# A change to a kernel

A Trainium2 kernel in raw Bass. Each change is traced through the code before it is run; then its result is given, and at the end why.

## The inputs

From the reference program:

~~~python
kernel_name = 'mk_decoder_postln_d2_seqx_r8_f597c8'
~~~

The reference program's inputs, by name, type and shape:

~~~text
x: float32 [32, 128, 128]
ctx_1024: float32 [32, 128, 128]
L0_attn_Wq: float32 [128, 2048]
L0_attn_Wk: float32 [128, 2048]
L0_attn_Wv: float32 [128, 2048]
L0_attn_Wo: float32 [2048, 128]
L0_attn_omega: float32 [16, 32]
L0_attn_mu_raw: float32 [16]
L0_attn_sigma_raw: float32 [16]
L0_attn_eta_raw: float32 [16]
L0_attn_gamma_raw: float32 [16]
L0_attn_tau: float32 [16]
L0_attn_nu_raw: float32 [16]
L0_xattn_igate_w: float32 [8, 384]
L0_xattn_igate_b: float32 [8]
L0_xattn_fgate_w: float32 [8, 384]
L0_xattn_fgate_b: float32 [8]
L0_xattn_ln_scale: float32 [128]
L0_ffn_gate_w: float32 [128, 8]
L0_ffn_gate_b: float32 [8]
L0_ffn_sh_w1: float32 [128, 512]
L0_ffn_sh_b1: float32 [512]
L0_ffn_sh_w2: float32 [512, 128]
L0_ffn_sh_b2: float32 [128]
L0_ffn_ew1: float32 [8, 128, 512]
L0_ffn_eb1: float32 [8, 512]
L0_ffn_ew2: float32 [8, 512, 128]
L0_ffn_eb2: float32 [8, 128]
L1_attn_Wqt: float32 [128, 32]
L1_attn_Wkt: float32 [128, 32]
L1_attn_Wqs: float32 [128, 96]
L1_attn_Wks: float32 [128, 96]
L1_attn_Wv: float32 [128, 128]
L1_attn_Wout: float32 [128, 128]
L1_attn_bout: float32 [128]
L1_attn_w_sigma: float32 [1]
L1_xattn_W: float32 [128, 256]
L1_xattn_b: float32 [128]
L1_ffn_gate_w: float32 [8, 128]
L1_ffn_lb_bias: float32 [8]
L1_ffn_expert_gate_w: float32 [8, 64, 128]
L1_ffn_expert_up_w: float32 [8, 64, 128]
L1_ffn_expert_down_w: float32 [8, 128, 64]
L1_ffn_shared_gate_w: float32 [128, 128]
L1_ffn_shared_up_w: float32 [128, 128]
L1_ffn_shared_down_w: float32 [128, 128]
~~~

## The kernel

This version passes the check below. Parts that the changes do not touch are left out, as marked.

~~~python
import math
from contextlib import ExitStack
import concourse.bass as bass
from concourse import mybir
B, N, D = 32, 128, 128
GB = 4
G = B // GB
W = GB * N
H0, DH0 = 16, 64
H1, DH1 = 8, 16
E0, I0 = 8, 512
CH = I0 // 128
E0S = E0 + 1
H2, DH2 = 16, 8
H2T = H2 // 4
E1, I1 = 8, 64
PAIRS = E1 * I1 // 128
BLK = PAIRS + 1
NEG = -1.0e30
LNS = 6
def decoder(nc, a, out, x5_scratch, x5T_scratch):
    fp32 = mybir.dt.float32
    ALU = mybir.AluOpType
    ACT = mybir.ActivationFunctionType
    X = mybir.AxisListType.X
    with ExitStack() as ctx:
        def sb(name, *shape):
            return ctx.enter_context(nc.sbuf_tensor(name, list(shape), fp32))
        def sem(name):
            return ctx.enter_context(nc.semaphore(name))
        bank = [ctx.enter_context(nc.psum_tensor(f"bank{i}", [128, W], fp32)) for i in range(8)]
        def rows(ap, d=D):
            return ap[:, 0:GB * d].rearrange("p (b d) -> p b d", b=GB)
        work = sb("work", 128, 24 * W)
        wk = [work[:, i * W:(i + 1) * W] for i in range(24)]
        streamed = ("x_row", "x_T", "ctx_row", "ctx_T")
        phase2 = ("w_g1", "w_u1", "w_d1", "sel2")
        res = {name: sb("sb_" + name, *a[name].shape) for name in a
               if name not in streamed + phase2 + ("dist", "tramp", "wvT0", "wo0")}
        res["dist"], res["tramp"] = wk[0][:, 0:N], wk[0][:, N:2 * N]
        res["wvT0"], res["wo0"] = (work[:, i * W:(i + 4) * W].rearrange("p (h d) -> p h d", h=H0) for i in (4, 8))
        late, at = {}, 10 * W
        for name in phase2:
            shape = a[name].shape
            size = shape[1] * shape[2]
            late[name] = work[0:shape[0], at:at + size].rearrange("p (k n) -> p k n", k=shape[1])
            at += size
        ident, dist, mask_ij, mask_ji, tramp, cols = (res[k] for k in
# ... lines 49 to 53 left out
        cosT, sinT, dec, dec_inv, wgt, bias_t = (sb(n, 128, H0, N) for n in
                                                 ("cosT", "sinT", "dec", "dec_inv", "wgt", "bias_t"))
        vo = sb("vo", 128, H0, D)
        par = res["par"]
        p_abs = sb("p_abs", 128, 4 * H0)
        p_sp = sb("p_sp", 128, 4 * H0)
        p_sig = sb("p_sig", 128, H0 + 1)
        p_col = sb("p_col", 128, 6, H0)
        q_scale = sb("q_scale", 128, 1)
        x_row, x_T, ctx_T = sb("x_row", 128, GB, D), sb("x_T", 128, W), sb("ctx_T", 128, W)
        v1 = sb("v1", 128, GB, H1, DH1 + 1)
        act_row = [sb(f"act_row{i}", 128, GB, D) for i in range(2)]
        act_T = sb("act_T", 128, W)
        resid = rows(wk[21])
# ... lines 68 to 73 left out
        gate = [wk[6 + i][0:8, :] for i in range(6)] + [sb("gate_ones", 8, W)]
# ... lines 75 to 81 left out
        csum, cbc = sb("csum", 128, GB), rows(wk[11])
        sel = sb("sel", 128, GB, E1)
        logit1, sel1 = sb("logit1", 128, G, GB, E1), sb("sel1", 128, G, GB, E1)
        router_sum = sb("router_sum", 128, 2, E1)
        wmean = sb("wmean", 8, 4)
        selT = wk[7][0:8, :]
        loaded, tables, par_a, par_v = sem("loaded"), sem("tables"), sem("par_a"), sem("par_v")
        in_x, in_ctx = sem("in_x"), sem("in_ctx")
        chain_v, chain_a = sem("chain_v"), sem("chain_a")
        q_proj, k_proj, v_proj = sem("q_proj"), sem("k_proj"), sem("v_proj")
        q_parts, k_parts, qk_rot = sem("q_parts"), sem("k_parts"), sem("qk_rot")
        squares, norms, norms_sb, diag_done = sem("squares"), sem("norms"), sem("norms_sb"), sem("diag_done")
        v_sb, score, maha, log_done = sem("v_sb"), sem("score"), sem("maha"), sem("log_done")
# ... lines 95 to 101 left out
        gate_max, gate_tot = sem("gate_max"), sem("gate_tot")
        mx_bc, arg_done, dmat, ctx_masked, qk1, c_done, num = (sem(n) for n in (
            "mx_bc", "arg_done", "dmat", "ctx_masked", "qk1", "c_done", "num"))
# ... lines 105 to 107 left out
        qkv2, q2_sb, kv2_sb, k2_masked, s2, z2, p2, pT2, pT2_sb, o2 = (sem(n) for n in (
            "qkv2", "q2_sb", "kv2_sb", "k2_masked", "s2", "z2", "p2", "pT2", "pT2_sb", "o2"))
# ... lines 110 to 112 left out
        tot, sums_done, in2, selT_ps, selT_sb = (sem(n) for n in ("tot", "sums_done", "in2", "selT_ps", "selT_sb"))
        gup, silu, h_done, y4, f_stats, f_rstd, f_out, out_done = (sem(n) for n in (
            "gup", "silu", "h_done", "y4", "f_stats", "f_rstd", "f_out", "out_done"))
        block = ctx.enter_context(nc.Block())
        @block.sync
        def _(sp):
            for name in res:
                sp.dma_start(res[name][:], a[name]).then_inc(loaded, 16)
            sp.sem_inc(stored, 16)
            sp.sem_inc(out_done, 16)
            with sp.Fori(0, G) as g:
                def src(name):
                    v = a[name]
                    return v[bass.ds(g, 1)].rearrange("g p n -> (g p) n")
                sp.wait_ge(stored, g * 32 + 16)
                sp.wait_ge(ln_out, g * LNS + 1)
                sp.dma_start(ctx_T[:], src("ctx_T")).then_inc(in_ctx, 16)
                sp.dma_start(wk[23][:], src("ctx_row")).then_inc(in_ctx, 16)
                sp.wait_ge(act_T_sb, g * 5 + 5)
                sp.dma_start(x5_scratch[bass.ds(g, 1)].rearrange("g p n -> (g p) n"),
                             act_row[0][:].rearrange("p b d -> p (b d)")).then_inc(stored, 16)
                sp.dma_start(x5T_scratch[bass.ds(g, 1)].rearrange("g p n -> (g p) n"),
                             act_T[:]).then_inc(stored, 16)
            sp.wait_ge(stored, G * 32 + 16)
            sp.wait_ge(f_out, 1)
            for name in phase2:
                sp.dma_start(late[name], a[name]).then_inc(in2, 16)
            with sp.Fori(0, G) as g:
                sp.wait_ge(f_out, g + 1)
                sp.wait_ge(out_done, g * 16 + 16)
                sp.dma_start(x_row[:].rearrange("p b d -> p (b d)"),
                             x5_scratch[bass.ds(g, 1)].rearrange("g p n -> (g p) n")).then_inc(in2, 16)
                sp.dma_start(x_T[:], x5T_scratch[bass.ds(g, 1)].rearrange("g p n -> (g p) n")).then_inc(in2, 16)
                sp.wait_ge(f_out, g + 2)
                sp.dma_start(out[bass.ds(g, 1)].rearrange("g b t d -> t (g b) d"),
                             act_row[0][:]).then_inc(out_done, 16)
            sp.wait_ge(out_done, 16 * G + 16)
        @block.vector
        def _(dve):
            v = nc.vector
            count = [0]
            def link(ins):
                count[0] += 1
                ins.then_inc(chain_v, 1)
                dve.wait_ge(chain_v, count[0])
            def restart():
                dve.sem_clear(chain_v)
                count[0] = 0
            restart()
            dve.wait_ge(loaded, 16 * len(res))
            v.scalar_tensor_tensor(p_abs[:], par[:, 0:64], -1.0, par[:, 0:64], ALU.mult, ALU.min).then_inc(par_v, 1)
            dve.wait_ge(par_a, 1)
            link(v.scalar_tensor_tensor(p_sp[:], par[:, 0:64], 0.0, p_abs[:], ALU.max, ALU.add))
            dve.wait_ge(par_a, 2)
            link(v.tensor_scalar(p_sig[:], p_sig[:], 1.0, None, ALU.add))
            link(v.reciprocal(p_sig[:], p_sig[:]))
            sig, eta, gam, nu = (p_sp[:, 16 * i:16 * i + 16] for i in range(4))
            tau = par[:, 64:80]
            mu = p_sig[:, 0:H0]
            neg_mu, coef, amp, neg_amp, base, rmu = (p_col[:, i, :] for i in range(6))
            link(v.tensor_scalar(mu, mu, 1.0e-4, None, ALU.add))
            v.tensor_scalar(neg_mu, mu, -1.0, None, ALU.mult)
            link(v.reciprocal(rmu, mu))
            link(v.scalar_tensor_tensor(amp, sig, 0.5, rmu, ALU.mult, ALU.mult))
            v.tensor_scalar(neg_amp, amp, -1.0, None, ALU.mult)
            link(v.tensor_tensor(base, eta, gam, ALU.add))
# ... lines 179 to 186 left out
            C3 = 2 * math.pi - C1 - C2
            PI = 3.1415925
            ang, turns, red = dec, dec_inv, wgt
            for h in range(H0):
                last = v.tensor_scalar(ang[:, h], tramp[:], res["freq"][:, h:h + 1], None, ALU.mult)
            link(last)
            for shift, dst in ((0.0, sinT), (0.25, cosT)):
                link(v.tensor_scalar(turns[:], ang[:], 1 / (2 * math.pi), shift, ALU.mult, ALU.add))
                link(v.tensor_scalar(turns[:], turns[:], MAGIC, None, ALU.add))
                link(v.tensor_scalar(turns[:], turns[:], -MAGIC, None, ALU.add))
                if shift:
                    dve.wait_ge(par_a, 3)
                link(v.scalar_tensor_tensor(red[:], turns[:], -C1, ang[:], ALU.mult, ALU.add))
                link(v.scalar_tensor_tensor(red[:], turns[:], -C2, red[:], ALU.mult, ALU.add))
                link(v.scalar_tensor_tensor(red[:], turns[:], -C3, red[:], ALU.mult, ALU.add))
                if shift:
                    link(v.tensor_scalar(red[:], red[:], math.pi / 2, None, ALU.add))
                v.tensor_scalar(red[:], red[:], PI, -PI, ALU.min, ALU.max).then_inc(par_v, 1)
            dve.wait_ge(par_a, 4)
            link(v.tensor_scalar(sinT[:], sinT[:], sgn, None, ALU.mult))
            for h in range(H0):
                last = v.tensor_scalar(dec[:, h], dist[:], neg_mu[:, h:h + 1], -30.0, ALU.mult, ALU.max)
            last.then_inc(par_v, 1)
            dve.wait_ge(par_a, 5)
            v.reciprocal(dec_inv[:], dec[:])
            link(v.tensor_tensor(bias_t[:], dec[:], dec[:], ALU.mult))
            for h in range(H0):
                last = v.tensor_scalar(bias_t[:, h], bias_t[:, h], neg_amp[:, h:h + 1], base[:, h:h + 1],
                                       ALU.mult, ALU.add)
            link(last)
            for h in range(H0):
                last = v.tensor_scalar(wgt[:, h], bias_t[:, h], nu[:, h:h + 1], None, ALU.mult)
            link(last)
            link(v.reciprocal(wgt[:], wgt[:]))
            link(v.scalar_tensor_tensor(wgt[:], dec[:], -2.0, wgt[:], ALU.mult, ALU.mult))
            v.memset(v1[:], 1.0).then_inc(par_v, 1)
            dve.wait_ge(par_a, 6)
            mask_b = mask_ij[:].unsqueeze(1).broadcast_to([128, H0, N])
            v.tensor_tensor(res["gate_w"][:, 1], res["gate_w"][:, 1], res["gate_w"][:, 2], ALU.add)
            v.memset(v2[:], 1.0)
            v.memset(gate[6][:], 1.0).then_inc(ln_out, 1)
            v.scalar_tensor_tensor(bias_t[:], bias_t[:], -0.5 * DH0, mask_b, ALU.mult, ALU.add).then_inc(tables, 1)
            dve.wait_ge(tables, 1)
            def norm(g, i, src, dst, stats=ln_stats, rs=ln_rstd, per=LNS, done=None):
                for b in range(GB):
                    last = v.bn_stats(st[:, b, :], src[:, b])
                link(last)
                for b in range(GB):
                    last = v.bn_aggr(mv[:, b, :], st[:, b, :])
                last.then_inc(stats, 1)
                dve.wait_ge(rs, g * per + i + 1)
                for b in range(GB):
                    last = v.tensor_scalar(dst[:, b], src[:, b], mv[:, b, 0:1], rstd[:, b:b + 1],
                                           ALU.subtract, ALU.mult)
                last.then_inc(done, 1)
            def bc(m):
                return m.unsqueeze(2).broadcast_to([128, m.shape[1], 8])
            def top2(p, oh1, oh2, m1, m2, t, r):
                rk = rank.unsqueeze(1).broadcast_to([128, m1.shape[1], 8])
                for oh, m in ((oh1, m1), (oh2, m2)):
                    q = p if oh is oh1 else t
                    link(v.tensor_reduce(m, q, X, ALU.max))
                    link(v.tensor_tensor(oh, q, bc(m), ALU.is_equal))
                    link(v.tensor_tensor(oh, oh, rk, ALU.mult))
                    link(v.tensor_reduce(r, oh, X, ALU.max))
                    link(v.tensor_tensor(oh, rk, bc(r), ALU.is_equal))
                    if oh is oh1:
                        link(v.scalar_tensor_tensor(t, oh, -4.0, p, ALU.mult, ALU.add))
            with dve.Fori(0, G) as g:
# ... lines 256 to 258 left out
                for s in range(H0 + 5):
# ... lines 260 to 277 left out
                    if 0 <= h < H0:
                        M = rows(wk[(11, 21)[h % 2]])
# ... lines 280 to 284 left out
                        link(last)
                        v.scalar_tensor_tensor(M, M, 0.0, bc_h(wgt, h), ALU.min, ALU.mult).then_inc(maha, 1)
                    h = s - 3
                    if 0 <= h < H0:
# ... lines 289 to 303 left out
                link(v.tensor_scalar(logf[:], bank[0][32:40, :], b_f, None, ALU.add))
                v.scalar_tensor_tensor(nabs[:], logf[:], -1.0, logf[:], ALU.mult, ALU.min).then_inc(gate_v, 1)
                dve.wait_ge(gate_a, g + 1)
                link(v.scalar_tensor_tensor(logf[:], logf[:], 0.0, e_g[:], ALU.min, ALU.subtract))
# ... lines 308 to 311 left out
                v.scalar_tensor_tensor(a_g[:], bank[0][0:8, :], b_i, csum_f[:], ALU.add,
                                       ALU.subtract).then_inc(gate_rows, 1)
                dve.wait_ge(gate_rows, g + 1)
                for b in range(GB):
                    c = slice(b * N, b * N + N)
                    last = v.tensor_tensor_scan(m_g[:, c], one[:, c], a_g[:, c], -3.0e38, ALU.mult, ALU.max)
                last.then_inc(gate_max, 1)
                dve.wait_ge(gate_max, g + 1)
                v.tensor_tensor(csum_f[:], csum_f[:], m_g[:], ALU.add).then_inc(gate_tot, 1)
                dve.wait_ge(gate_aT, g + 1)
                link(v.tensor_copy(aT[:].rearrange("p b h -> p (b h)"), bank[2][:, 0:GB * H1]))
                for s in range(H1 + 1):
                    if s < H1:
                        dve.wait_ge(mx_bc, g * H1 + s + 1)
                        if s >= 2:
                            dve.wait_ge(c_done, g * H1 + s - 1)
# ... lines 328 to 370 left out
                link(v.tensor_reduce(m1, pr, X, ALU.max))
                v.tensor_tensor(t, pr, bc(m1), ALU.subtract).then_inc(rt_v, 1)
                dve.wait_ge(rt_a, g + 1)
                link(v.tensor_reduce(ssum, ex, X, ALU.add))
# ... lines 375 to 399 left out
                        for b in range(GB):
                            last = v.scalar_tensor_tensor(acc[:, b], y[:, b], wexp[:, b, e - 1:e], acc[:, b],
                                                          ALU.mult, ALU.add)
                        last.then_inc(moe_acc, 1)
                    dve.wait_ge(moe_acc, g * E0S + e + 1)
                norm(g, 3, resid, act_row[0], done=ln_out)
                dve.wait_ge(qkv2, g + 1)
                v.tensor_scalar(wk[0][:], bank[0][:], q_scale[:], None, ALU.mult).then_inc(q2_sb, 1)
                for s in range(H2):
                    dve.wait_ge(s2, g * H2 + s + 1)
                    S = rows(bank[4 + s % 2])
                    link(v.tensor_reduce(negmax[:, s % 2, :], S, X, ALU.max, negate=True))
                    if s >= 3:
                        dve.wait_ge(pT2, g * H2 + s - 2)
                    v.tensor_tensor(rows(wk[4 + s % 3]), S, negmax[:, s % 2, :].unsqueeze(2)
                                    .broadcast_to([128, GB, N]), ALU.add).then_inc(z2, 1)
                dve.wait_ge(o2, g * H2 + H2)
                ov = [bank[6 + i][:, 0:2 * H2 * (DH2 + 1)].rearrange("p (b h d) -> p b h d", b=2, h=H2)
# ... lines 418 to 483 left out
        def _(act):
            count = [0]
            def link(ins):
                count[0] += 1
                ins.then_inc(chain_a, 1)
                act.wait_ge(chain_a, count[0])
            def restart():
                act.sem_clear(chain_a)
                count[0] = 0
            def fn(o, i, f, **k):
                return nc.scalar.activation(o, i, f, **k)
            restart()
            act.preload_act_table_set("natural_log_exp_and_others")
            act.wait_ge(par_v, 1)
            link(fn(p_abs[:], p_abs[:], ACT.Exp))
            fn(p_abs[:], p_abs[:], ACT.Ln, bias=1.0).then_inc(par_a, 1)
            fn(p_sig[:], par[:, 80:97], ACT.Exp, scale=-1.0).then_inc(par_a, 1)
            for i, dst in enumerate((sinT, cosT)):
                act.wait_ge(par_v, 2 + i)
                fn(dst[:], wgt[:], ACT.Sin).then_inc(par_a, 1)
            act.preload_act_table_set("natural_log_exp_and_others")
            for c in range(4):
                act.wait_ge(fold, c + 1)
                fn(vo[:, 4 * c:4 * c + 4].rearrange("p h d -> p (h d)"), bank[c][:], ACT.Copy).then_inc(fold_sb, 1)
            act.wait_ge(par_v, 4)
            fn(dec[:], dec[:], ACT.Exp).then_inc(par_a, 1)
            act.wait_ge(par_v, 5)
            fn(bias_t[:], bias_t[:], ACT.Ln).then_inc(par_a, 1)
            def norm(g, i, stats=ln_stats, rs=ln_rstd, per=LNS):
                act.wait_ge(stats, g * per + i + 1)
                link(fn(ln_t[:], mv[:, :, 1], ACT.Ln, bias=res["cols"][:, 5:6]))
                fn(rstd[:], ln_t[:], ACT.Exp, scale=-0.5).then_inc(rs, 1)
            def to_T(g, i, src_bank):
                act.wait_ge(act_tr, g * 5 + i + 1)
                fn(act_T[:], src_bank[:], ACT.Copy).then_inc(act_T_sb, 1)
            with act.Fori(0, G) as g:
                restart()
                for s in range(H0 + 7):
                    h = s - 4
                    if 0 <= h < H0:
# ... lines 524 to 526 left out
                        P = rows(wk[13 + h % 3])
# ... lines 528 to 553 left out
                    if 0 <= h < H0:
                        act.wait_ge(maha, g * H0 + h + 1)
                        fn(wk[(11, 21)[h % 2]][:], wk[(11, 21)[h % 2]][:], ACT.Ln, bias=1.0).then_inc(log_done, 1)
                norm(g, 0)
                to_T(g, 0, bank[4])
                act.wait_ge(gate_v, g + 1)
                link(fn(gate[1][:], gate[0][:], ACT.Exp))
                fn(gate[1][:], gate[1][:], ACT.Ln, bias=res["cols"][0:8, 6:7]).then_inc(gate_a, 1)
                for h in range(H1):
                    act.wait_ge(arg_done, g * H1 + h + 1)
                    fn(wk[h % 2][:], wk[h % 2][:], ACT.Exp).then_inc(dmat, 1)
                act.wait_ge(gate_T, g + 1)
                fn(eM[:].rearrange("p b h -> p (b h)"), bank[0][:, 0:GB * H1], ACT.Exp, scale=-1.0).then_inc(gate_eM, 1)
                norm(g, 1)
                norm(g, 2)
                to_T(g, 1, bank[6])
                act.wait_ge(rt_v, g + 1)
                fn(rt[4][:], rt[3][:], ACT.Exp).then_inc(rt_a, 1)
                for e in range(E0S):
                    for c in range(CH):
                        act.wait_ge(up, g * E0S * CH + e * CH + c + 1)
                        if e >= 2:
                            act.wait_ge(down, g * E0S + e - 1)
                        fn(wk[4 * (e % 2) + c][:], bank[c][:], ACT.Gelu_apprx_tanh,
                           bias=res["b_up"][:, e, c:c + 1]).then_inc(gelu, 1)
                act.preload_act_table_set("natural_log_exp_and_others")
                norm(g, 3)
                to_T(g, 2, bank[6])
                act.wait_ge(qkv2, g + 1)
                fn(wk[1][:], bank[1][:], ACT.Copy).then_inc(kv2_sb, 1)
                fn(v2[:, :, :, 0:DH2], bank[2][:].rearrange("p (b h d) -> p b h d", b=GB, h=H2),
                   ACT.Copy).then_inc(kv2_sb, 1)
                for s in range(H2 + 2):
                    if s < H2:
                        act.wait_ge(z2, g * H2 + s + 1)
                        fn(wk[4 + s % 3][:], wk[4 + s % 3][:], ACT.Exp).then_inc(p2, 1)
                    h = s - 2
                    if h >= 0:
# ... lines 592 to 601 left out
            act.wait_ge(rl_v, G)
            fn(work[:, 0:B * E1], logit1[:].rearrange("p g b e -> p (g b e)"), ACT.Exp, scale=-1.0).then_inc(rl_a, 1)
            act.wait_ge(sums_done, 1)
            with act.Fori(0, G) as g:
# ... lines 606 to 611 left out
                    fn(wk[p % 2][:], bank[p % 2][:], ACT.Silu).then_inc(silu, 1)
                act.preload_act_table_set("natural_log_exp_and_others")
                norm(g, 0, f_stats, f_rstd, 1)
        @block.gpsimd
        def _(pool):
            q = nc.gpsimd
            pool.wait_ge(loaded, 16 * len(res))
            with pool.Fori(0, G) as g:
                for name, tile in (("x_T", x_T[:]), ("x_row", x_row[:].rearrange("p b d -> p (b d)"))):
                    q.dma_start(tile, a[name][bass.ds(g, 1)].rearrange("g p n -> (g p) n")).then_inc(in_x, 16)
                for s in range(H0 + 5):
                    if s < H0:
                        pool.wait_ge(q_parts, g * H0 + s + 1)
                        if s >= 2:
                            pool.wait_ge(score, g * H0 + s - 1)
                        q.tensor_tensor(wk[4 + s % 2][:], wk[0][:], wk[1][:], ALU.add).then_inc(qk_rot, 1)
                    h = s - 1
                    if 0 <= h < H0:
                        pool.wait_ge(norms_sb, g * H0 + h + 1)
                        if h >= 2:
                            pool.wait_ge(score, g * H0 + h - 1)
                        q.tensor_tensor(rows(wk[(22, 10)[h % 2]]), ident[:].unsqueeze(1).broadcast_to([128, GB, N]),
                                        nrm[:, h % 2, 0:4].unsqueeze(2).broadcast_to([128, GB, N]),
                                        ALU.mult).then_inc(diag_done, 1)
                    if s < H0:
                        pool.wait_ge(k_parts, g * H0 + s + 1)
                        q.tensor_tensor(wk[6 + s % 2][:], wk[2][:], wk[3][:], ALU.add).then_inc(qk_rot, 1)
                    h = s - 5
                    if 0 <= h < H0:
                        pool.wait_ge(sums_inv, g * H0 + h + 1)
                        P = rows(wk[13 + h % 3])
                        q.tensor_tensor(P, P, rsum[:, h % 2, :].unsqueeze(2).broadcast_to([128, GB, N]),
                                        ALU.mult).then_inc(prob, 1)
                pool.wait_ge(in_ctx, g * 32 + 32)
                for h in range(H1):
                    if h >= 2:
                        pool.wait_ge(qk1, g * H1 + h - 1)
                    q.tensor_tensor(wk[2 + h % 2][:], ctx_T[:], head_mask1[:, h:h + 1].broadcast_to([128, W]),
                                    ALU.mult).then_inc(ctx_masked, 1)
                pool.wait_ge(ln_out, g * LNS + 4)
                q.tensor_tensor(rows(wk[10]), act_row[1][:],
                                res["b_sh"][:].unsqueeze(1).broadcast_to([128, GB, D]), ALU.add).then_inc(xb_done, 1)
                pool.wait_ge(xb_done, g * 2 + 1)
                q.tensor_tensor(rows(wk[10]), rows(wk[10]), act_row[1][:], ALU.add).then_inc(xb_done, 1)
                for h in range(H2):
                    pool.wait_ge(kv2_sb, g * 2 + 1)
                    if h >= 2:
                        pool.wait_ge(s2, g * H2 + h - 1)
                    q.tensor_tensor(wk[2 + h % 2][:], wk[1][:], head_mask2[:, h:h + 1].broadcast_to([128, W]),
                                    ALU.mult).then_inc(k2_masked, 1)
        @block.tensor
        def _(pe):
            def mm(o, l, r, start=True, stop=True):
                return nc.tensor.matmul(o, l, r, start=start, stop=stop, skip_group_check=True)
            def transposes(dst, src, sem_out):
                for b in range(GB):
                    last = nc.tensor.transpose(rows(dst)[:, b], src[:, b], ident[:])
                last.then_inc(sem_out, 1)
            pe.wait_ge(loaded, 16 * len(res))
            for c in range(4):
                for h in range(4 * c, 4 * c + 4):
                    last = mm(rows(bank[c])[:, h % 4], res["wvT0"][:, h], res["wo0"][:, h], start=h % 4 == 0)
                last.then_inc(fold, 1)
            pe.wait_ge(fold_sb, 4)
            pe.wait_ge(tables, 1)
            with pe.Fori(0, G) as g:
                pe.wait_ge(in_x, g * 32 + 32)
                for s in range(H0 + 7):
# ... lines 680 to 687 left out
                    if 0 <= h < H0:
# ... lines 689 to 691 left out
                        S = bank[4 + h % 2]
# ... lines 693 to 732 left out
                pe.wait_ge(act_T_sb, g * 5 + 1)
                mm(bank[0][0:40, :], gw[:, 0], act_T[:], start=False).then_inc(gates, 1)
                def gate_columns(dst, src, sem_out):
                    for b in range(GB):
                        last = mm(dst[:, b * H1:b * H1 + H1], src[:, b * N:b * N + N], ident[0:8, 0:8], start=b == 0)
                    last.then_inc(sem_out, 1)
# ... lines 739 to 742 left out
                for s in range(H1 + 2):
                    if s < H1:
                        if s >= 2:
                            pe.wait_ge(arg_done, g * H1 + s - 1)
                        else:
                            pe.wait_ge(gate_max, g + 1)
                        mm(bank[4 + s % 2][:], res["sel8"][:, s], gate[5][:]).then_inc(mx_bc, 1)
                        pe.wait_ge(ctx_masked, g * H1 + s + 1)
                        if s >= 2:
                            pe.wait_ge(c_done, g * H1 + s - 1)
                        for b in range(GB):
                            last = mm(rows(bank[6 + s % 2])[:, b], rows(wk[2 + s % 2])[:, b], rows(act_T)[:, b],
                                      start=b == 0)
# ... lines 756 to 772 left out
                for s in range(E0S + 1):
                    if s < E0S:
                        for c in range(CH):
                            if s > 0:
                                pe.wait_ge(gelu, g * E0S * CH + (s - 1) * CH + c + 1)
                            mm(bank[c][:], res["w_up"][:, s, c * 128:c * 128 + 128], act_T[:]).then_inc(up, 1)
                    e = s - 1
                    if e >= 0:
# ... lines 781 to 796 left out
                            last = mm(rows(bank[7])[:, b], wexpT[:, b * N:b * N + N], res["b_down"][:],
                                      start=b == 0)
                        last.then_inc(rt_bias, 1)
                pe.wait_ge(ln_out, g * LNS + 5)
                transposes(bank[6], act_row[0], act_tr)
                pe.wait_ge(act_T_sb, g * 5 + 3)
                mm(bank[0][:], res["wq2"][:], act_T[:])
                mm(bank[1][:], res["wk2"][:], act_T[:])
                for b in range(GB):
                    last = mm(rows(bank[2])[:, b], rows(act_T)[:, b], res["wv2"][:], start=b == 0)
                last.then_inc(qkv2, 1)
                pe.wait_ge(q2_sb, g + 1)
                pe.wait_ge(kv2_sb, g * 2 + 2)
                ov = [bank[6 + i][:, 0:2 * H2 * (DH2 + 1)].rearrange("p (b h d) -> p b h d", b=2, h=H2)
                      for i in range(2)]
                for s in range(H2 + 3):
                    if s < H2:
                        pe.wait_ge(k2_masked, g * H2 + s + 1)
                        if s >= 2:
# ... lines 816 to 819 left out
                        last.then_inc(s2, 1)
                    h = s - 2
                    if 0 <= h < H2:
                        pe.wait_ge(p2, g * H2 + h + 1)
                        if h >= 2:
                            pe.wait_ge(pT2_sb, g * H2 + h - 1)
                        transposes(bank[2 + h % 2], rows(wk[4 + h % 3]), pT2)
                    h = s - 3
                    if h >= 0:
                        pe.wait_ge(pT2_sb, g * H2 + h + 1)
                        for b in range(GB):
                            last = mm(ov[b // 2][:, b % 2, h, :], rows(wk[7 + h % 2])[:, b], v2[:, b, h, :],
                                      start=h == 0 and b % 2 == 0)
# ... lines 833 to 857 left out
            with pe.Fori(0, G) as g:
# ... lines 859 to 861 left out
                last.then_inc(selT_ps, 1)
                pe.wait_ge(in2, g * 32 + 32 + 16 * len(phase2))
                for s in range(BLK + 1):
                    p = s
# ... lines 866 to 883 left out
def layouts(inp):
# ... lines 885 to 887 left out
    def row_groups(x):
        return c(x.reshape(G, GB, N, D).transpose(0, 2, 1, 3).reshape(G, N, W))
    def T_groups(x):
        return c(x.reshape(G, GB, N, D).transpose(0, 3, 1, 2).reshape(G, D, W))
    def tile(v):
        return c(np.tile(v.reshape(1, -1), (128, 1)))
    def heads(w, parts):
        r = w.reshape(D, 2, H0, DH0)
        return c(np.stack([r[:, p] for p in parts], 2).reshape(D, H0, len(parts) * DH0))
    def spread(i_gate, f_gate, shape):
        r = np.zeros((40,) + shape[1:], i_gate.dtype)
        r[0:8], r[32:40] = i_gate.reshape(shape), f_gate.reshape(shape)
        return r
    i = np.arange(128)
    f32 = np.float32
    cols = np.zeros((128, 40), f32)
# ... lines 904 to 910 left out
    a = dict(
# ... lines 912 to 914 left out
        dist=np.abs(i[:, None] - i).astype(f32),
        mask_ij=np.where(i[:, None] >= i, 0, NEG).astype(f32),
        mask_ji=np.where(i[:, None] <= i, 0, NEG).astype(f32),
        tramp=c(np.tile(i.astype(f32), (128, 1))),
        cols=cols,
        par=tile(np.concatenate([f["L0_attn_" + k] for k in
                                 ("sigma_raw", "eta_raw", "gamma_raw", "nu_raw", "tau", "mu_raw")]
                                + [f["L1_attn_w_sigma"]])),
        freq=c(np.tile(f["L0_attn_omega"].T, (4, 1))),
        wq0=heads(f["L0_attn_Wq"], (0, 1)), wk0=heads(f["L0_attn_Wk"], (0, 1)),
        wvT0=c(f["L0_attn_Wv"].T.reshape(2, H0, DH0, D).transpose(0, 2, 1, 3).reshape(128, H0, D)),
        wo0=c(f["L0_attn_Wo"].reshape(2, H0, DH0, D).transpose(0, 2, 1, 3).reshape(128, H0, D)),
        gate_w=spread(f["L0_xattn_igate_w"], f["L0_xattn_fgate_w"], (H1, 3, D)).transpose(2, 1, 0).copy(),
        gate_b=spread(f["L0_xattn_igate_b"], f["L0_xattn_fgate_b"], (H1, 1)),
        ln_scale=tile(f["L0_xattn_ln_scale"]),
        sel8=c(np.broadcast_to(-1.0 * (e[:, None] == e)[:, :, None], (8, 8, 128)).astype(f32)),
        gw0=c(f["L0_ffn_gate_w"]), gate_b0=tile(f["L0_ffn_gate_b"]),
        w_up=c(np.concatenate([f["L0_ffn_sh_w1"][None], f["L0_ffn_ew1"]]).transpose(1, 0, 2)),
        b_up=c(np.concatenate([f["L0_ffn_sh_b1"][None], f["L0_ffn_eb1"]]).reshape(E0S, CH, 128).transpose(2, 0, 1)),
        w_down=c(np.concatenate([f["L0_ffn_sh_w2"][None], f["L0_ffn_ew2"]])
                 .reshape(E0S, CH, 128, D).transpose(2, 0, 1, 3)),
        b_sh=tile(f["L0_ffn_sh_b2"]), b_down=c(f["L0_ffn_eb2"]),
        wq2=c(np.concatenate([f["L1_attn_Wqt"], f["L1_attn_Wqs"]], 1)),
        wk2=c(np.concatenate([f["L1_attn_Wkt"], f["L1_attn_Wks"]], 1)),
# ... lines 939 to 951 left out
def kernel(**inputs):
# ... lines 953 to 957 left out
    aps = {k: nc.dram_tensor("in_" + k, v.shape, fp32, kind="ExternalInput").ap() for k, v in arrays.items()}
    out = nc.dram_tensor("out", (B, N, D), fp32, kind="ExternalOutput").ap()
    x5 = nc.dram_tensor("x5_scratch", (G, 128, W), fp32, kind="Internal").ap()
    x5T = nc.dram_tensor("x5T_scratch", (G, 128, W), fp32, kind="Internal").ap()
# ... lines 962 to 965 left out
~~~

## The check

Each version is built for the chip and then run in the instruction-level simulator with its race detector on. The run must end, and the outputs must be finite and agree with the reference within bounds. A version can fail by a data race, a semaphore race, a deadlock, NaN or inf, wrong values, a read of memory that it has not written, or a refusal by the build. The simulator fills memory that was never written with NaN and refuses most reads of bytes that still belong to an earlier tile.

## Change 1, to the kernel above

~~~diff
--- before.py
+++ after.py
@@ -19,13 +19,13 @@
 NEG = -1.0e30
 LNS = 6
 def decoder(nc, a, out, x5_scratch, x5T_scratch):
-    fp32 = mybir.dt.float32
+    fp32, bf16 = mybir.dt.float32, mybir.dt.bfloat16
     ALU = mybir.AluOpType
     ACT = mybir.ActivationFunctionType
     X = mybir.AxisListType.X
     with ExitStack() as ctx:
-        def sb(name, *shape):
-            return ctx.enter_context(nc.sbuf_tensor(name, list(shape), fp32))
+        def sb(name, *shape, dtype=fp32):
+            return ctx.enter_context(nc.sbuf_tensor(name, list(shape), dtype))
         def sem(name):
             return ctx.enter_context(nc.semaphore(name))
         bank = [ctx.enter_context(nc.psum_tensor(f"bank{i}", [128, W], fp32)) for i in range(8)]
@@ -36,8 +36,12 @@
         streamed = ("x_row", "x_T", "ctx_row", "ctx_T")
         phase2 = ("w_g1", "w_u1", "w_d1", "sel2")
         res = {name: sb("sb_" + name, *a[name].shape) for name in a
-               if name not in streamed + phase2 + ("dist", "tramp", "wvT0", "wo0")}
+               if name not in streamed + phase2 + ("dist", "tramp", "wvT0", "wo0", "sel24")}
         res["dist"], res["tramp"] = wk[0][:, 0:N], wk[0][:, N:2 * N]
+        res["sel24"] = work[0:72, 2 * W:4 * W].rearrange("p (h n) -> p h n", h=H1)
+        for_tables = ("par", "cols", "tramp", "freq", "dist", "mask_ij")
+        rest = [name for name in res if name not in for_tables]
+        sel24, m_parts = sb("sel24", 72, H1, 128, dtype=bf16), sb("m_parts", 72, W, dtype=bf16)
         res["wvT0"], res["wo0"] = (work[:, i * W:(i + 4) * W].rearrange("p (h d) -> p h d", h=H0) for i in (4, 8))
         late, at = {}, 10 * W
         for name in phase2:
@@ -58,7 +62,7 @@
         p_abs = sb("p_abs", 128, 4 * H0)
         p_sp = sb("p_sp", 128, 4 * H0)
         p_sig = sb("p_sig", 128, H0 + 1)
-        p_col = sb("p_col", 128, 6, H0)
+        p_col = sb("p_col", 128, 7, H0)
         q_scale = sb("q_scale", 128, 1)
         x_row, x_T, ctx_T = sb("x_row", 128, GB, D), sb("x_T", 128, W), sb("ctx_T", 128, W)
         v1 = sb("v1", 128, GB, H1, DH1 + 1)
@@ -85,7 +89,8 @@
         router_sum = sb("router_sum", 128, 2, E1)
         wmean = sb("wmean", 8, 4)
         selT = wk[7][0:8, :]
-        loaded, tables, par_a, par_v = sem("loaded"), sem("tables"), sem("par_a"), sem("par_v")
+        loaded, loaded_first, tables, par_a, par_v = (sem(n) for n in (
+            "loaded", "loaded_first", "tables", "par_a", "par_v"))
         in_x, in_ctx = sem("in_x"), sem("in_ctx")
         chain_v, chain_a = sem("chain_v"), sem("chain_a")
         q_proj, k_proj, v_proj = sem("q_proj"), sem("k_proj"), sem("v_proj")
@@ -116,7 +121,9 @@
         block = ctx.enter_context(nc.Block())
         @block.sync
         def _(sp):
-            for name in res:
+            for name in for_tables:
+                sp.dma_start(res[name][:], a[name]).then_inc(loaded_first, 16)
+            for name in rest:
                 sp.dma_start(res[name][:], a[name]).then_inc(loaded, 16)
             sp.sem_inc(stored, 16)
             sp.sem_inc(out_done, 16)
@@ -159,7 +166,7 @@
                 dve.sem_clear(chain_v)
                 count[0] = 0
             restart()
-            dve.wait_ge(loaded, 16 * len(res))
+            dve.wait_ge(loaded_first, 16 * len(for_tables))
             v.scalar_tensor_tensor(p_abs[:], par[:, 0:64], -1.0, par[:, 0:64], ALU.mult, ALU.min).then_inc(par_v, 1)
             dve.wait_ge(par_a, 1)
             link(v.scalar_tensor_tensor(p_sp[:], par[:, 0:64], 0.0, p_abs[:], ALU.max, ALU.add))
@@ -169,7 +176,7 @@
             sig, eta, gam, nu = (p_sp[:, 16 * i:16 * i + 16] for i in range(4))
             tau = par[:, 64:80]
             mu = p_sig[:, 0:H0]
-            neg_mu, coef, amp, neg_amp, base, rmu = (p_col[:, i, :] for i in range(6))
+            neg_mu, coef, amp, neg_amp, base, rmu, rnu = (p_col[:, i, :] for i in range(7))
             link(v.tensor_scalar(mu, mu, 1.0e-4, None, ALU.add))
             v.tensor_scalar(neg_mu, mu, -1.0, None, ALU.mult)
             link(v.reciprocal(rmu, mu))
@@ -190,38 +197,38 @@
             for h in range(H0):
                 last = v.tensor_scalar(ang[:, h], tramp[:], res["freq"][:, h:h + 1], None, ALU.mult)
             link(last)
-            for shift, dst in ((0.0, sinT), (0.25, cosT)):
-                link(v.tensor_scalar(turns[:], ang[:], 1 / (2 * math.pi), shift, ALU.mult, ALU.add))
-                link(v.tensor_scalar(turns[:], turns[:], MAGIC, None, ALU.add))
-                link(v.tensor_scalar(turns[:], turns[:], -MAGIC, None, ALU.add))
-                if shift:
-                    dve.wait_ge(par_a, 3)
-                link(v.scalar_tensor_tensor(red[:], turns[:], -C1, ang[:], ALU.mult, ALU.add))
-                link(v.scalar_tensor_tensor(red[:], turns[:], -C2, red[:], ALU.mult, ALU.add))
-                link(v.scalar_tensor_tensor(red[:], turns[:], -C3, red[:], ALU.mult, ALU.add))
-                if shift:
-                    link(v.tensor_scalar(red[:], red[:], math.pi / 2, None, ALU.add))
-                v.tensor_scalar(red[:], red[:], PI, -PI, ALU.min, ALU.max).then_inc(par_v, 1)
+            link(v.tensor_scalar(turns[:], ang[:], 1 / (2 * math.pi), MAGIC, ALU.mult, ALU.add))
+            link(v.tensor_scalar(turns[:], turns[:], -MAGIC, None, ALU.add))
+            link(v.scalar_tensor_tensor(red[:], turns[:], -C1, ang[:], ALU.mult, ALU.add))
+            link(v.scalar_tensor_tensor(red[:], turns[:], -C2, red[:], ALU.mult, ALU.add))
+            link(v.scalar_tensor_tensor(red[:], turns[:], -C3, red[:], ALU.mult, ALU.add))
+            link(v.tensor_scalar(red[:], red[:], PI, -PI, ALU.min, ALU.max))
+            v.tensor_scalar(turns[:], red[:], math.pi / 2, -2 * math.pi, ALU.is_gt, ALU.mult).then_inc(par_v, 1)
+            dve.wait_ge(par_v, 2)
+            link(v.scalar_tensor_tensor(turns[:], red[:], math.pi / 2, turns[:], ALU.add, ALU.add))
+            v.tensor_scalar(turns[:], turns[:], PI, -PI, ALU.min, ALU.max).then_inc(par_v, 1)
             dve.wait_ge(par_a, 4)
             link(v.tensor_scalar(sinT[:], sinT[:], sgn, None, ALU.mult))
             for h in range(H0):
                 last = v.tensor_scalar(dec[:, h], dist[:], neg_mu[:, h:h + 1], -30.0, ALU.mult, ALU.max)
             last.then_inc(par_v, 1)
             dve.wait_ge(par_a, 5)
-            v.reciprocal(dec_inv[:], dec[:])
             link(v.tensor_tensor(bias_t[:], dec[:], dec[:], ALU.mult))
             for h in range(H0):
                 last = v.tensor_scalar(bias_t[:, h], bias_t[:, h], neg_amp[:, h:h + 1], base[:, h:h + 1],
                                        ALU.mult, ALU.add)
+            last.then_inc(par_v, 1)
+            link(v.reciprocal(rnu, nu))
+            link(v.tensor_scalar(rnu, rnu, -2.0, None, ALU.mult))
+            v.memset(v1[:], 1.0)
+            v.memset(m_parts[:], 0.0)
+            dve.wait_ge(par_a, 6)
+            for h in range(H0):
+                last = v.scalar_tensor_tensor(wgt[:, h], dec[:, h], rnu[:, h:h + 1], wgt[:, h], ALU.mult, ALU.mult)
             link(last)
-            for h in range(H0):
-                last = v.tensor_scalar(wgt[:, h], bias_t[:, h], nu[:, h:h + 1], None, ALU.mult)
-            link(last)
-            link(v.reciprocal(wgt[:], wgt[:]))
-            link(v.scalar_tensor_tensor(wgt[:], dec[:], -2.0, wgt[:], ALU.mult, ALU.mult))
-            v.memset(v1[:], 1.0).then_inc(par_v, 1)
-            dve.wait_ge(par_a, 6)
             mask_b = mask_ij[:].unsqueeze(1).broadcast_to([128, H0, N])
+            dve.wait_ge(loaded, 16 * len(rest))
+            v.tensor_copy(sel24[:], res["sel24"])
             v.tensor_tensor(res["gate_w"][:, 1], res["gate_w"][:, 1], res["gate_w"][:, 2], ALU.add)
             v.memset(v2[:], 1.0)
             v.memset(gate[6][:], 1.0).then_inc(ln_out, 1)
@@ -315,8 +322,11 @@
                 for b in range(GB):
                     c = slice(b * N, b * N + N)
                     last = v.tensor_tensor_scan(m_g[:, c], one[:, c], a_g[:, c], -3.0e38, ALU.mult, ALU.max)
-                last.then_inc(gate_max, 1)
-                dve.wait_ge(gate_max, g + 1)
+                link(last)
+                link(v.tensor_copy(m_parts[0:8, :], m_g[:]))
+                link(v.tensor_tensor(logf[:], m_g[:], m_parts[0:8, :], ALU.subtract))
+                link(v.tensor_copy(m_parts[32:40, :], logf[:]))
+                v.tensor_tensor(m_parts[64:72, :], logf[:], m_parts[32:40, :], ALU.subtract).then_inc(gate_max, 1)
                 v.tensor_tensor(csum_f[:], csum_f[:], m_g[:], ALU.add).then_inc(gate_tot, 1)
                 dve.wait_ge(gate_aT, g + 1)
                 link(v.tensor_copy(aT[:].rearrange("p b h -> p (b h)"), bank[2][:, 0:GB * H1]))
@@ -403,7 +413,7 @@
                         last.then_inc(moe_acc, 1)
                     dve.wait_ge(moe_acc, g * E0S + e + 1)
                 norm(g, 3, resid, act_row[0], done=ln_out)
-                dve.wait_ge(qkv2, g + 1)
+                dve.wait_ge(qkv2, g * 3 + 2)
                 v.tensor_scalar(wk[0][:], bank[0][:], q_scale[:], None, ALU.mult).then_inc(q2_sb, 1)
                 for s in range(H2):
                     dve.wait_ge(s2, g * H2 + s + 1)
@@ -498,17 +508,21 @@
             link(fn(p_abs[:], p_abs[:], ACT.Exp))
             fn(p_abs[:], p_abs[:], ACT.Ln, bias=1.0).then_inc(par_a, 1)
             fn(p_sig[:], par[:, 80:97], ACT.Exp, scale=-1.0).then_inc(par_a, 1)
-            for i, dst in enumerate((sinT, cosT)):
-                act.wait_ge(par_v, 2 + i)
-                fn(dst[:], wgt[:], ACT.Sin).then_inc(par_a, 1)
+            act.wait_ge(par_v, 2)
+            fn(sinT[:], wgt[:], ACT.Sin).then_inc(par_a, 1)
+            act.wait_ge(par_v, 3)
+            fn(cosT[:], dec_inv[:], ACT.Sin).then_inc(par_a, 1)
             act.preload_act_table_set("natural_log_exp_and_others")
+            act.wait_ge(par_a, 4)
+            act.wait_ge(par_v, 4)
+            link(fn(dec_inv[:], dec[:], ACT.Exp, scale=-1.0))
+            fn(dec[:], dec[:], ACT.Exp).then_inc(par_a, 1)
+            act.wait_ge(par_v, 5)
+            link(fn(bias_t[:], bias_t[:], ACT.Ln))
+            fn(wgt[:], bias_t[:], ACT.Exp, scale=-1.0).then_inc(par_a, 1)
             for c in range(4):
                 act.wait_ge(fold, c + 1)
                 fn(vo[:, 4 * c:4 * c + 4].rearrange("p h d -> p (h d)"), bank[c][:], ACT.Copy).then_inc(fold_sb, 1)
-            act.wait_ge(par_v, 4)
-            fn(dec[:], dec[:], ACT.Exp).then_inc(par_a, 1)
-            act.wait_ge(par_v, 5)
-            fn(bias_t[:], bias_t[:], ACT.Ln).then_inc(par_a, 1)
             def norm(g, i, stats=ln_stats, rs=ln_rstd, per=LNS):
                 act.wait_ge(stats, g * per + i + 1)
                 link(fn(ln_t[:], mv[:, :, 1], ACT.Ln, bias=res["cols"][:, 5:6]))
@@ -579,8 +593,9 @@
                 act.preload_act_table_set("natural_log_exp_and_others")
                 norm(g, 3)
                 to_T(g, 2, bank[6])
-                act.wait_ge(qkv2, g + 1)
+                act.wait_ge(qkv2, g * 3 + 1)
                 fn(wk[1][:], bank[1][:], ACT.Copy).then_inc(kv2_sb, 1)
+                act.wait_ge(qkv2, g * 3 + 3)
                 fn(v2[:, :, :, 0:DH2], bank[2][:].rearrange("p (b h d) -> p b h d", b=GB, h=H2),
                    ACT.Copy).then_inc(kv2_sb, 1)
                 for s in range(H2 + 2):
@@ -615,7 +630,8 @@
         @block.gpsimd
         def _(pool):
             q = nc.gpsimd
-            pool.wait_ge(loaded, 16 * len(res))
+            pool.wait_ge(loaded_first, 16 * len(for_tables))
+            pool.wait_ge(loaded, 16 * len(rest))
             with pool.Fori(0, G) as g:
                 for name, tile in (("x_T", x_T[:]), ("x_row", x_row[:].rearrange("p b d -> p (b d)"))):
                     q.dma_start(tile, a[name][bass.ds(g, 1)].rearrange("g p n -> (g p) n")).then_inc(in_x, 16)
@@ -667,7 +683,8 @@
                 for b in range(GB):
                     last = nc.tensor.transpose(rows(dst)[:, b], src[:, b], ident[:])
                 last.then_inc(sem_out, 1)
-            pe.wait_ge(loaded, 16 * len(res))
+            pe.wait_ge(loaded_first, 16 * len(for_tables))
+            pe.wait_ge(loaded, 16 * len(rest))
             for c in range(4):
                 for h in range(4 * c, 4 * c + 4):
                     last = mm(rows(bank[c])[:, h % 4], res["wvT0"][:, h], res["wo0"][:, h], start=h % 4 == 0)
@@ -746,7 +763,7 @@
                             pe.wait_ge(arg_done, g * H1 + s - 1)
                         else:
                             pe.wait_ge(gate_max, g + 1)
-                        mm(bank[4 + s % 2][:], res["sel8"][:, s], gate[5][:]).then_inc(mx_bc, 1)
+                        mm(bank[4 + s % 2][:], sel24[:, s], m_parts[:]).then_inc(mx_bc, 1)
                         pe.wait_ge(ctx_masked, g * H1 + s + 1)
                         if s >= 2:
                             pe.wait_ge(c_done, g * H1 + s - 1)
@@ -800,13 +817,12 @@
                 pe.wait_ge(ln_out, g * LNS + 5)
                 transposes(bank[6], act_row[0], act_tr)
                 pe.wait_ge(act_T_sb, g * 5 + 3)
-                mm(bank[0][:], res["wq2"][:], act_T[:])
-                mm(bank[1][:], res["wk2"][:], act_T[:])
+                mm(bank[1][:], res["wk2"][:], act_T[:]).then_inc(qkv2, 1)
+                mm(bank[0][:], res["wq2"][:], act_T[:]).then_inc(qkv2, 1)
                 for b in range(GB):
                     last = mm(rows(bank[2])[:, b], rows(act_T)[:, b], res["wv2"][:], start=b == 0)
                 last.then_inc(qkv2, 1)
                 pe.wait_ge(q2_sb, g + 1)
-                pe.wait_ge(kv2_sb, g * 2 + 2)
                 ov = [bank[6 + i][:, 0:2 * H2 * (DH2 + 1)].rearrange("p (b h d) -> p b h d", b=2, h=H2)
                       for i in range(2)]
                 for s in range(H2 + 3):
@@ -823,6 +839,8 @@
                         pe.wait_ge(p2, g * H2 + h + 1)
                         if h >= 2:
                             pe.wait_ge(pT2_sb, g * H2 + h - 1)
+                        else:
+                            pe.wait_ge(kv2_sb, g * 2 + 2)
                         transposes(bank[2 + h % 2], rows(wk[4 + h % 3]), pT2)
                     h = s - 3
                     if h >= 0:
@@ -927,7 +945,7 @@
         gate_w=spread(f["L0_xattn_igate_w"], f["L0_xattn_fgate_w"], (H1, 3, D)).transpose(2, 1, 0).copy(),
         gate_b=spread(f["L0_xattn_igate_b"], f["L0_xattn_fgate_b"], (H1, 1)),
         ln_scale=tile(f["L0_xattn_ln_scale"]),
-        sel8=c(np.broadcast_to(-1.0 * (e[:, None] == e)[:, :, None], (8, 8, 128)).astype(f32)),
+        sel24=c(np.broadcast_to(-1.0 * (np.arange(72)[:, None] % 32 == e)[:, :, None], (72, 8, 128)).astype(f32)),
         gw0=c(f["L0_ffn_gate_w"]), gate_b0=tile(f["L0_ffn_gate_b"]),
         w_up=c(np.concatenate([f["L0_ffn_sh_w1"][None], f["L0_ffn_ew1"]]).transpose(1, 0, 2)),
         b_up=c(np.concatenate([f["L0_ffn_sh_b1"][None], f["L0_ffn_eb1"]]).reshape(E0S, CH, 128).transpose(2, 0, 1)),
~~~

### Trace

1. Hunks in order.
- `sb` takes a dtype.
- `res` drops `sel24` from allocation, then maps it onto `work[0:72, 2W:4W]`. `for_tables` and `rest` are built, bf16 `sel24` and `m_parts` are allocated, and the `wvT0`/`wo0` assignment follows.
- `p_col` gets 7 columns.
- New semaphore `loaded_first`; the sync queue loads `for_tables`, then `rest`.
- DVE setup: first wait, `rnu`, sine/cosine argument path through `turns`, new `wgt` formula, `sel24` copy.
- DVE gates: three-part bf16 split of `m_g` into `m_parts` rows 0, 32 and 64; `gate_max` moved.
- `qkv2` rises 3 per group instead of 1.
- ACT setup is reordered, with the fold copies last.
- Pool and PE wait on both load semaphores.
- The broadcast matmul uses `sel24` and `m_parts`.
- The layer-1 projections are reordered; the `kv2_sb` wait moves.
- `sel8` becomes `sel24` in `layouts`.

2. `sel24` shapes. `work[0:72, 2W:4W]` has 1024 columns and h=8, so n=128, matching (72, 8, 128). `% 32 == e` picks rows e, 32+e and 64+e. Rows 8..31 and 40..63 select nothing, and `v.memset(m_parts[:], 0.0)` keeps them finite. The matmul has K=72, M=128, N=512 with both operands bf16, and its output fills one fp32 bank. The three parts add up in fp32 to almost all of m's mantissa. Closed.

3. Which names does the sync queue load? At `res = {...}` the comprehension leaves out `dist`, `tramp`, `wvT0`, `wo0` and `sel24`. The next lines put `dist`, `tramp` and `sel24` back. Then `rest = [name for name in res if name not in for_tables]` runs. It is a list, so its contents are fixed at that point. Only two lines later does `res["wvT0"], res["wo0"] = ...` add the last two keys.

4. Are those two loaded by anything else? The old loop was `for name in res`, run inside the block after all keys existed, so it covered both. The new loops are `for name in for_tables` (par, cols, tramp, freq, dist, mask_ij) and `for name in rest`. Neither has `wvT0` or `wo0`. The other printed DMAs load `late`, `ctx_T`, `ctx_row`, `x_T`, `x_row` and the scratch tensors. No printed line writes `work[:, 4W:12W]` before the first group.

5. Do the waits hide this? The loop raises `loaded` by 16 for each name in `rest`, and `pe.wait_ge(loaded, 16 * len(rest))` asks for exactly that. The counts agree, so PE does not hang; it proceeds. Its first work is `mm(rows(bank[c])[:, h % 4], res["wvT0"][:, h], res["wo0"][:, h], ...)`. At c=0, h=0 the stationary operand is `wk[4][:, 0:128]` and the moving operand `wk[8][:, 0:128]`. Could another engine have written them? Pool writes `wk[4]` only after `q_parts`, which depends on PE projections behind `pe.wait_ge(tables, 1)`, itself after the fold. The setup tables `ang`, `turns`, `red` are `dec`, `dec_inv` and `wgt`, allocated apart from `work`. The bytes are unwritten at h=0, at h=8 and at h=15. `vo` would then be NaN for every head.

6. Remaining setup counts. `par_v`: 1 after `p_abs`, 2 after the `turns` correction, 3 after the clamp, 4 after `dec`, 5 after the affine on `bias_t`. ACT waits 1, 2, 3, 4, 5. `par_a`: 1 and 2, then 3 sine, 4 cosine, 5 `dec`, 6 `wgt`. DVE waits 1, 2, 4, 5, 6. Both sets match.

7. Can ACT overwrite `dec_inv` while cosine still reads it? `act.wait_ge(par_a, 4)` closes that. Can ACT overwrite `wgt` while sine reads it? That write comes after the same wait. DVE's in-place clamp of `turns` follows a link, and its earlier read of `red` stays a read beside ACT's read.

8. The cosine argument is red + pi/2, minus 2pi where red > pi/2, so it stays within [-pi, pi]. The new `wgt` is exp(-ln b) * dec * (-2/nu), which equals the old -2*dec/(b*nu). Closed.

9. ACT fold copies now follow `act.wait_ge(par_v, 5)`. DVE reaches 5 without any fold result, and its `loaded` wait comes later still. No cycle is seen.

10. `qkv2`: group g gives 3g+1 for `bank[1]`, 3g+2 for `bank[0]` and 3g+3 for `bank[2]`. Consumers wait for those values: g=0 gives 1, 2, 3; g=7 gives 22, 23, 24. The Trainium skill's TensorE page says matmuls complete in program order, so the counts identify the banks. The removed `kv2_sb` wait returns at h=0 and 1, before the transposes overwrite `bank[2]`. The K copy from `bank[1]` is covered through `k2_masked`, which follows Pool's `kv2_sb` wait. What the S matmuls write is left out.

11. `m_parts` across groups: PE's last read at s=7 is ordered before DVE's later work through `mx_bc`. In the split, each copy is linked before its reader.

12. Is `v.tensor_tensor(m_parts[64:72, :], logf[:], m_parts[32:40, :], ...)` legal? The second input starts at partition 32. The line that defines `logf` is left out, but its use beside `e_g` points to partition 0. The Trainium skill's VectorE page says the compiler back end refuses a `tensor_tensor` whose SBUF inputs start at different partitions, and describes a hang only when a later instruction shares the second input's quadrant. So a refusal is a real alternative if this build runs that back-end check; the printed lines do not show that it does.

13. Weighing. Steps 3 to 5 hold on every schedule: the frozen `rest` list omits `wvT0` and `wo0`, and the first PE instructions read them. If the build accepts the cross-quadrant subtraction, this is the first thing met at run time, before any NaN could reach an output. The refusal from step 12 would come earlier, but it rests on a left-out definition and on which checks the build applies. The forecast is a read of memory never written, with a build refusal second and NaN as a later consequence.

Verdict before the run: it reads memory that it has not written, or goes out of bounds (chance of passing: 2 in 100).

### Result

The version read memory that it had not written, or went out of bounds.

~~~text
RuntimeError: Attempt to read data for sbuf tensor work (id: 6) accessed memory that's uninitialized
~~~

## Why change 1 failed

Another version passed the same check. Against the failing version:

~~~diff
--- before.py
+++ after.py
@@ -39,10 +39,10 @@
                if name not in streamed + phase2 + ("dist", "tramp", "wvT0", "wo0", "sel24")}
         res["dist"], res["tramp"] = wk[0][:, 0:N], wk[0][:, N:2 * N]
         res["sel24"] = work[0:72, 2 * W:4 * W].rearrange("p (h n) -> p h n", h=H1)
+        sel24, m_parts = sb("sel24", 72, H1, 128, dtype=bf16), sb("m_parts", 72, W, dtype=bf16)
+        res["wvT0"], res["wo0"] = (work[:, i * W:(i + 4) * W].rearrange("p (h d) -> p h d", h=H0) for i in (4, 8))
         for_tables = ("par", "cols", "tramp", "freq", "dist", "mask_ij")
         rest = [name for name in res if name not in for_tables]
-        sel24, m_parts = sb("sel24", 72, H1, 128, dtype=bf16), sb("m_parts", 72, W, dtype=bf16)
-        res["wvT0"], res["wo0"] = (work[:, i * W:(i + 4) * W].rearrange("p (h d) -> p h d", h=H0) for i in (4, 8))
         late, at = {}, 10 * W
         for name in phase2:
             shape = a[name].shape
~~~

The message names `work` and no instruction. The reader is likely the first fold matmul, `mm(rows(bank[c])[:, h % 4], res["wvT0"][:, h], res["wo0"][:, h], ...)`.

The rule comes from Python and the code. `rest = [name for name in res if name not in for_tables]` is a list fixed when that line runs, but `res["wvT0"]` and `res["wo0"]` are assigned two lines later. The sync queue's setup loops load only `for_tables` and `rest`, and no printed DMA loads the two weights elsewhere, so neither weight is loaded into `work[:, 4W:12W]`. `pe.wait_ge(loaded, 16 * len(rest))` counts the same short list. It is therefore met, and PE reads unwritten columns. The original had no such snapshot: its `for name in res` ran inside the block, after every key existed, and `16 * len(res)` counted all of them.

The repair puts the `wvT0`/`wo0` assignment above `rest`. Both names then get a DMA, and the `loaded` target rises by 32. This cures the fault, because the weights really arrive before the fold. The `sel24, m_parts` allocation moves with it and has no bearing.

A chip would be harmed too: by the code no DMA ever brings these weights, so `vo` would be built from whatever SBUF held (not run).

The trace in hindsight. The forecast was right. Steps 3 to 5 decided it: the frozen list, the absent DMAs, and a wait that agrees with the short list. Step 4 covers printed lines only, and the message fits it without naming the reader. Step 12 rested on the left-out definition of `logf`. The subtraction with `m_parts[32:40, :]` is also in the version that passed, so this check's build accepts it. That settles the doubt about refusal here, but not what a chip does with inputs in different quadrants, if `logf` starts in another one. Step 10 left the S matmuls' banks open because those lines are unseen, though the printed DVE line `S = rows(bank[4 + s % 2])` shows where S is read; the passing version keeps that reordering, and the check found no fault in it.

To carry over. When a load loop over a dictionary is split into lists built earlier, check that every key is assigned before the list is built, since a wait sized by the same list will agree with the omission and not expose it.
